# A change to a kernel

A Trainium2 kernel in raw Bass for eight cores. Each change is traced through the code before it is run; then its result is given, and at the end why.

## The inputs

From the reference program:

~~~python
kernel_name = 'mk_seq_postln_d1_jaxref_r8_28b925'
_drawn_inputs = setup_inputs
def setup_inputs(seed: int=0):
    np.random.seed(seed)
    _w = jnp.asarray
    def _L0_attn_setup():
        import math
        import jax, jax.numpy as jnp
        import numpy as np
        B, T, C, H = (8, 128, 128, 16)
        HD = C // H
        key = jax.random.key(seed)
        ks = jax.random.split(key, 7)
        return {'x': jax.random.normal(ks[0], (B, T, C), dtype=jnp.float32), 'Wattn': jax.random.normal(ks[1], (C, 3 * C), dtype=jnp.float32) * 0.02, 'battn': jax.random.normal(ks[2], (3 * C,), dtype=jnp.float32) * 0.02, 'Wproj': jax.random.normal(ks[3], (C, C), dtype=jnp.float32) * 0.02, 'bproj': jax.random.normal(ks[4], (C,), dtype=jnp.float32) * 0.02, 'embk': jax.random.normal(ks[5], (T, HD), dtype=jnp.float32) * 0.02, 'embv': jax.random.normal(ks[6], (T, HD), dtype=jnp.float32) * 0.02}
    _L0_attn_in = _L0_attn_setup()
    def _L0_ffn_setup():
        import jax, jax.numpy as jnp
        import numpy as np
        B, S, H, I, E_ROUTED, TOP_K = (8, 256, 128, 256, 8, 2)
        def _expert(x, Wg, Wu, Wd):
            return jax.nn.silu(x @ Wg.T) * (x @ Wu.T) @ Wd.T
        key = jax.random.key(seed)
        ks = jax.random.split(key, 9)
        s = 0.02
        return {'x': jax.random.normal(ks[0], (B, S, H), dtype=jnp.float32), 'Wg_s': jax.random.normal(ks[1], (I, H), dtype=jnp.float32) * s, 'Wu_s': jax.random.normal(ks[2], (I, H), dtype=jnp.float32) * s, 'Wd_s': jax.random.normal(ks[3], (H, I), dtype=jnp.float32) * s, 'Wg': jax.random.normal(ks[4], (E_ROUTED, I, H), dtype=jnp.float32) * s, 'Wu': jax.random.normal(ks[5], (E_ROUTED, I, H), dtype=jnp.float32) * s, 'Wd': jax.random.normal(ks[6], (E_ROUTED, H, I), dtype=jnp.float32) * s, 'Wr': jax.random.normal(ks[7], (E_ROUTED, H), dtype=jnp.float32) * s, 'rb': jnp.zeros((E_ROUTED,), dtype=jnp.float32)}
    _L0_ffn_in = _L0_ffn_setup()
    _d = {'L0_attn_x': _L0_attn_in['x'], 'L0_attn_Wattn': _L0_attn_in['Wattn'], 'L0_attn_battn': _L0_attn_in['battn'], 'L0_attn_Wproj': _L0_attn_in['Wproj'], 'L0_attn_bproj': _L0_attn_in['bproj'], 'L0_attn_embk': _L0_attn_in['embk'], 'L0_attn_embv': _L0_attn_in['embv'], 'L0_ffn_Wg_s': _L0_ffn_in['Wg_s'], 'L0_ffn_Wu_s': _L0_ffn_in['Wu_s'], 'L0_ffn_Wd_s': _L0_ffn_in['Wd_s'], 'L0_ffn_Wg': _L0_ffn_in['Wg'], 'L0_ffn_Wu': _L0_ffn_in['Wu'], 'L0_ffn_Wd': _L0_ffn_in['Wd'], 'L0_ffn_Wr': _L0_ffn_in['Wr'], 'L0_ffn_rb': _L0_ffn_in['rb']}
    _x0 = _d['L0_attn_x']
    _d['L0_attn_x'] = jax.random.normal(jax.random.fold_in(jax.random.key(seed), 1), (16, 256, 128), dtype=_x0.dtype)
    del _x0
    return _d
def setup_inputs(seed=0):
    import zlib
    import numpy as np
    out = dict(_drawn_inputs(seed))
    spreads = {'L0_ffn_rb': (0.0, 0.8)}
    factors = {'L0_attn_Wattn': 7.242,
     'L0_attn_battn': 8.0,
     'L0_attn_Wproj': 6.179,
     'L0_attn_bproj': 2.747,
     'L0_attn_embk': 8.0,
     'L0_attn_embv': 8.0,
     'L0_ffn_Wg_s': 6.703,
     'L0_ffn_Wu_s': 6.509,
     'L0_ffn_Wd_s': 6.449,
     'L0_ffn_Wg': 8.0,
     'L0_ffn_Wu': 8.0,
     'L0_ffn_Wd': 8.0,
     'L0_ffn_Wr': 8.0}
    for name, (base, spread) in spreads.items():
        noise = np.random.default_rng([zlib.crc32(name.encode()), seed]).standard_normal(out[name].shape)
        drawn = base * np.exp(spread * noise) if base else spread * noise
        out[name] = jnp.asarray(drawn.astype(out[name].dtype))
    for name, factor in factors.items():
        out[name] = (out[name] * factor).astype(out[name].dtype)
    return out
~~~

## The kernel

This version passes the check below. Parts that the changes do not touch are left out, as marked.

~~~python
from contextlib import ExitStack
import concourse.bass as bass
from concourse import mybir
ALU = mybir.AluOpType
ACT = mybir.ActivationFunctionType
AX = mybir.AxisListType
F32 = mybir.dt.float32
F16 = mybir.dt.float16
BF16 = mybir.dt.bfloat16
I32 = mybir.dt.int32
CORES = 8
P = 128
# ... lines 13 to 28 left out
def layer_norm_step(nc, dve, chain, base, src, src_ready, w, step):
    if step > 1:
        dve.wait_ge(chain, base + w.before(step))
# ... lines 32 to 39 left out
    elif step == 2:
        nc.vector.tensor_scalar(w.half, w.mean_var[:, :, 1], EPS, 0.5, ALU.add, ALU.mult).then_inc(chain, 1)
    elif step == 3:
        nc.vector.tensor_scalar(w.root.bitcast(I32), w.half.bitcast(I32), -0.5, w.ROOT_BITS, ALU.mult,
                                ALU.add).then_inc(chain, 1)
    elif step == 4:
        nc.vector.tensor_tensor(w.prod, w.half, w.root, ALU.mult).then_inc(chain, 1)
    elif step == 5:
        nc.vector.tensor_tensor(w.square, w.prod, w.root, ALU.mult).then_inc(chain, 1)
    elif step == 6:
        nc.vector.scalar_tensor_tensor(out=w.square, in0=w.square, scalar=-5.0 / 3.0, in1=w.square, op0=ALU.add,
                                       op1=ALU.mult).then_inc(chain, 1)
    elif step == 7:
        for to in (w.root, w.prod):
            nc.vector.scalar_tensor_tensor(out=to, in0=w.square, scalar=1.25, in1=to, op0=ALU.add,
                                           op1=ALU.mult).then_inc(chain, 1)
    elif step == 8:
        nc.vector.tensor_tensor(w.square, w.prod, w.root, ALU.mult).then_inc(chain, 1)
        nc.vector.tensor_scalar(w.half, w.root, -1.5 ** 3, None, ALU.mult).then_inc(chain, 1)
    elif step == 9:
        nc.vector.scalar_tensor_tensor(out=w.root, in0=w.square, scalar=-2.0 / 3.0, in1=w.half, op0=ALU.add,
                                       op1=ALU.mult).then_inc(chain, 1)
def layer_norm_apply(nc, dve, root_ready, value, dst, src, w, done):
    dve.wait_ge(root_ready, value)
    for i in range(w.rows):
        nc.vector.tensor_scalar(dst[:, i, :], src[:, i, :], w.mean_var[:, i, 0:1], w.root[:, i:i + 1], ALU.subtract,
                                ALU.mult).then_inc(done, 1)
def attention_and_experts(nc, x, first, Wkv, xT1, bv, Wp, bp, ekrows, evrows, Wup, Wdn, WrT, rb,
                          ident_in, masks_in, quad_mask_in, seld_in, causal_in, tri_in, out):
    B, T, C = x.shape
    D = C // H
    REL = T - P
    G = T // 8
    PAIRS = G // 2
    SCALE = 1.0 / float(D) ** 0.5
    QUADS = H // 4
    E1, I = Wup.shape[2], Wup.shape[3]
    E = E1 - 1
    TILES = B * T // P
    CH = T // P
# ... lines 80 to 86 stand in the diff
    assert B == 2 and C == P and T == 2 * P and D == 8 and I == 2 * P
    ctx = ExitStack()
    with ctx:
        def sem(name):
            return ctx.enter_context(nc.semaphore(name))
        def sb(name, shape, dt):
            return ctx.enter_context(nc.sbuf_tensor(name, shape, dt))
        xTh = sb("xTh", [P, TILES * P], F16)
        xTl = sb("xTl", [P, TILES * P], F16)
# ... lines 96 to 99 left out
        wrh = sb("wrh", [P, E], F16)
        wrl = sb("wrl", [P, E], F16)
        rb_bc = sb("rb_bc", [P, E], F32)
        tri = sb("tri", [P, E, E], F32)
# ... lines 104 to 106 left out
        sums = [sb(f"sums{n}", [P, G], F32) for n in range(B)]
        sums_turned = [sb(f"sums_turned{n}", [G, P], F32) for n in range(B)]
# ... lines 109 to 111 left out
        ln = [LayerNorm(sb, f"ln{n}", CH) for n in range(B)]
        ln2 = [LayerNorm(sb, f"ln2_{c}", CH) for c in range(B)]
# ... lines 114 to 120 stand in the diff
        rank = sb("rank", [P, CH, E], F32)
        weight = [sb(f"weight{c}", [P, CH, E1], F32) for c in range(B)]
        w32 = sb("w32", [P, 2, E1 * I], F32)
        wr32 = sb("wr32", [P, E], F32)
        first_in = sb("first_in", [P, T + C + 2], F32)
        wkv = sb("wkv", [P, 2 * C], F32)
        wq, wk, wv = first_in[:, T:T + C], wkv[:, 0:C], wkv[:, C:2 * C]
        bqk_col = first_in[:, T + C:T + C + 2]
        bks_col = sb("bks_col", [P, 1], F32)
        bv_bc = sb("bv_bc", [P, C], F32)
        bp_bc = sb("bp_bc", [P, C], F32)
        masks = sb("masks", [P, 2, P], F16)
        quad_mask = sb("quad_mask", [P, 32], F16)
        seld = sb("seld", [P, 8 * D], F16)
        causal_sel = sb("causal_sel", [P, P + 32], BF16)
# ... lines 136 to 142 stand in the diff
        xTb = [first_in[:, 0:T], sb("xTb1", [P, T], F32)]
        xb = [sb(f"xb{m}", [P, 2, C], F32) for m in range(B)]
        qs = [sb(f"qs{m}", [P, 2, T], F16) for m in range(B)]
        qbd = sb("qbd", [P, 2, G, P], F16)
        quads = sb("quads", [P, QUADS * (G * 32 + 2 * T)], F16)
        q_quad = quads[:, 0:QUADS * G * 32].rearrange("p (q g c) -> p q g c", q=QUADS, g=G)
        q_spread, k_spread = (quads[:, at:at + QUADS * T].rearrange("p (q t) -> p q t", q=QUADS)
# ... lines 150 to 157 stand in the diff
        WB = [P * (g // (G // 2) + 1) for g in range(G)]
        PB = [sum(WB[:g]) for g in range(G)]
        prob = sb("prob", [P, sum(WB)], F32)
        pt0 = sb("pt0", [P, G * P], F32)
        pt1 = sb("pt1", [P, G * P // 2], F32)
        z1 = sb("z1", [P, H // 4, T], F32)
        z2 = sb("z2", [P, H, 4, 16], F32)
        S = [ctx.enter_context(nc.psum_tensor(f"S{i}", [P, 512], F32)) for i in range(4)]
        TB = [ctx.enter_context(nc.psum_tensor(f"TB{i}", [P, 512], F32)) for i in range(3)]
        XB = ctx.enter_context(nc.psum_tensor("XB", [P, 512], F32))
        by_unit = qbd[:, :, :, :].rearrange("p a g c -> p (a g c)").bitcast(F32)
        acc = [by_unit[:, TOK * c:TOK * (c + 1)].rearrange("p (i c) -> p i c", i=CH) for c in range(0, 2)]
        res = [by_unit[:, TOK * c:TOK * (c + 1)].rearrange("p (i c) -> p i c", i=CH) for c in range(2, 4)]
        sg = [by_unit[:, TOK * i:TOK * (i + 1)] for i in range(4, 4 + HELD)]
        hid = [by_unit[:, TOK * i:TOK * (i + 1)] for i in range(4 + HELD, 4 + 2 * HELD)]
        hidh, hidl = ([quads[:, TOK * i:TOK * (i + 1)] for i in range(at, at + KEPT)] for at in (0, KEPT))
# ... lines 174 to 192 left out
        wkv_in = sem("wkv_in")
        bv_in = sem("bv_in")
        bp_in = sem("bp_in")
        masks_ready = sem("masks_ready")
# ... lines 197 to 200 left out
        ek_in = sem("ek_in")
# ... lines 202 to 207 left out
        warm_ready = sem("warm_ready")
        prob_zeroed = sem("prob_zeroed")
# ... lines 210 to 215 stand in the diff
        q_ready = sem("q_ready")
        k_ready = sem("k_ready")
# ... lines 218 to 232 stand in the diff
        q_spread_in = sem("q_spread_in")
        k_spread_in = sem("k_spread_in")
# ... lines 235 to 238 left out
        q2_done = sem("q2_done")
# ... lines 240 to 257 left out
        x1_done = sem("x1_done")
# ... lines 259 to 268 left out
        gate_done = sem("gate_done")
        rank_chain = sem("rank_chain")
# ... lines 271 to 279 left out
        eps_ready = sem("eps_ready")
# ... lines 281 to 285 left out
        ORDER = [15, 14, 13, 12, 11, 10, 1, 0, 9, 8, 3, 2, 7, 6, 5, 4]
# ... lines 287 to 289 left out
        GROUPS = [(28, 1), (28, 0), (24, 1), (24, 0), (20, 1), (20, 0), (0, 0), (16, 1), (16, 0), (4, 0), (12, 0),
# ... lines 291 to 294 left out
        BY_DVE = [[2, 4, 7, 9], [1, 3, 4, 5, 7, 9, 10]]
        BY_ACT = [[i for i in range(NG) if i not in by_dve] for by_dve in BY_DVE]
# ... lines 297 to 299 left out
        GP = G // 4
        PIECES = [3, 2, 0, 1]
        PIECE_AT = [0, 4, 6, 12]
# ... lines 303 to 308 left out
        def y_ready_wait(eng, n, i):
            eng.wait_ge(y_ready, n * len(Y_ORDER) + Y_ORDER.index(i) + 1)
        def y_out_wait(eng, n, i):
            if i in Y_ACT:
                eng.wait_ge(y_out_a, n * len(Y_ACT) + Y_ACT.index(i) + 1)
            else:
                eng.wait_ge(y_out_v, n * len(Y_DVE) + Y_DVE.index(i) + 1)
        def group_out_wait(eng, n, g):
            done, by = (tr_out_a, BY_ACT) if g in BY_ACT[n] else (tr_out_v, BY_DVE)
            eng.wait_ge(done, sum(map(len, by[:n])) + count(g, by[n]))
# ... lines 319 to 323 left out
        def by_head(part, g0, groups):
            return (qbd[:, part, g0:g0 + groups, :].rearrange("p g (h t) -> p g h t", h=H),
                    qs[0][:, part, 8 * g0:8 * (g0 + groups)].rearrange("p (g t) -> p g t", t=8).unsqueeze(2)
                    .broadcast_to([P, groups, H, 8]),
                    masks[:, 0, :].rearrange("p (h t) -> p h t", h=H).unsqueeze(1).broadcast_to([P, groups, H, 8]))
# ... lines 329 to 338 left out
        def _(sp):
            def spill_q(m):
                sp.wait_ge(qlo_done, m + 1)
                for a in range(2):
                    sp.dma_start(qd[m][a].rearrange("d h t -> h d t"),
                                 qs[m][:, a, 0:qd[m].shape[3]]).then_inc(q_spill[m], 16)
            def spread_q(m):
                sp.wait_ge(q_spill[m], 32)
                src = qd[m].rearrange("a d h t -> (a d) (h t)")
                sp.dma_start(q2rep[m][:, :, :].rearrange("p h t -> p (h t)"),
                             src.unsqueeze(1).broadcast_to([2 * D, 8, src.shape[1]])).then_inc(q2rep_in[m], 16)
# ... lines 350 to 368 left out
            def spread_rden(n):
                sp.wait_ge(rden_spill[n], 16)
                sp.dma_start(rden[n][:, :], rdend[n].unsqueeze(0).broadcast_to([D, H, T])).then_inc(y1_back[n], 16)
            def spill_y2(n):
                y_out_wait(sp, n, 2)
                y_out_wait(sp, n, 3)
                for quad in range(4):
                    at = slice(32 * quad, 32 * quad + 32)
                    sp.dma_start(y2d[n][quad, 0:32 * Z2_ROW].rearrange("(p f) -> p f", p=32),
                                 z2[at, :, :, :].rearrange("p h w j -> p (h w j)")).then_inc(y2_spill[n][quad // 2], 16)
# ... lines 379 to 381 left out
                    sp.dma_start(yT2[n][:, P * half:P * half + P].rearrange("p (w j) -> p w j", j=16),
                                 own_windows(n, half)).then_inc(y2_back[n], 16)
# ... lines 384 to 392 stand in the diff
            sp.dma_start(bv_bc[:, :], bv.partition_broadcast(P)).then_inc(bv_in, 16)
            sp.dma_start(ident[:, :], ident_in).then_inc(ident_ready, 16)
# ... lines 395 to 397 left out
            spill_quads(0, (qlo_done, 2), qs[1], q_quad_spill)
            spill_q(1)
            spill_quads(1, (klo_done, 2), ks[1], k_quad_spill)
# ... lines 401 to 424 left out
            for c in range(B):
                sp.wait_ge(fin_done, (c + 1) * CH)
                sp.dma_start(o[:, c * CH:c * CH + CH, :], res[c][:, :, :]).then_inc(stored, 16)
            sp.wait_ge(stored, 16 * B)
        @block.gpsimd
        def _(pool):
            for base, width in ((0, P), (PB[G // 2], 2 * P)):
                by_group = prob[:, base:base + G // 2 * width].rearrange("p (g w) -> p g w", w=width)
# ... lines 433 to 448 stand in the diff
                                        bp_bc[:, :].unsqueeze(1).broadcast_to([P, 2, C]), ALU.add).then_inc(xpb_done, 1)
            def low_half(i, hi, lo):
                pool.wait_ge(w32_in, 16 * (i + 1))
                nc.gpsimd.tensor_tensor(lo, w32[:, i % 2, :], hi, ALU.subtract).then_inc(w_lo_done, 1)
            def load_weights(i, src):
# ... lines 454 to 471 stand in the diff
                    pool.dma_start(wuph[:, w, :, :].rearrange("p e i -> p (e i)"),
# ... lines 473 to 477 left out
            pool.wait_ge(ev_in, 16)
# ... lines 479 to 484 stand in the diff
            pool.wait_ge(router_in, 3 * 16)
# ... lines 486 to 488 left out
            nc.gpsimd.tensor_tensor(wrl[:, :], wr32[:, :], wrh[:, :], ALU.subtract).then_inc(wr_done, 1)
# ... lines 490 to 493 left out
            pool.dma_start(wdnh[:, :, :, :].rearrange("p e a c -> p (e a c)"),
# ... lines 495 to 500 stand in the diff
                pool.wait_ge(hi_done, n + 1)
                nc.gpsimd.tensor_tensor(hidl[n % KEPT][:, :], hid[n % HELD][:, :], hidh[n % KEPT][:, :],
                                        ALU.subtract).then_inc(lo_done, 1)
# ... lines 504 to 506 left out
        def _(pe):
# ... lines 508 to 510 left out
            def project_q(m, bank_):
# ... lines 512 to 518 stand in the diff
                    last = nc.tensor.matmul(bank_[:, C * i:C * i + C], xTb[m][:, P * i:P * i + P], wv, start=True,
                                            stop=True)
                last.then_inc(v_ready, 1)
# ... lines 522 to 544 stand in the diff
            def by_token_wait(n, o):
                if n == 0 and o in (0, 2, 4, 8):
                    pe.wait_ge(sel_done, (0, 2, 4, 8).index(o) + 1)
                if o in PIECE_AT:
                    i = PIECE_AT.index(o)
                    if n or i >= 2:
                        pe.wait_ge(q2_done, 2 + i + 1 if n else i - 1)
            def scores(n, o):
# ... lines 553 to 556 left out
                elif n and o < 2:
                    pe.wait_ge(exp_done, n * PAIRS - 1 + o)
                elif n:
# ... lines 560 to 564 left out
                if n == 0:
# ... lines 566 to 570 left out
                    if o == 0:
                        pe.wait_ge(klo_done, n + 1)
# ... lines 573 to 575 left out
                else:
                    for a in range(2):
                        for quad in range(QUADS):
                            at = slice(32 * quad, 32 * quad + 32)
# ... lines 580 to 597 left out
            def turn(n, i):
                g0, blk = GROUPS[i]
                done = 1 + max(ORDER.index(g0 // 2), ORDER.index(g0 // 2 + 1))
                pe.wait_ge(exp_done, n * PAIRS + done)
# ... lines 602 to 607 left out
                for j in range(4):
                    at = PB[g0 + j] + P * blk
# ... lines 610 to 628 left out
            def relative(n, i, blk):
# ... lines 630 to 635 left out
                for jj in range(8):
                    j = 8 * (i - 2) + jj
                    for half in range(blk, 2):
                        for u in range(2):
                            w = slice(4 * u, 4 * u + 4)
                            at = 64 * half + 32 * u
# ... lines 642 to 648 left out
            def turn_sums(n):
                pe.wait_ge(rden_done, n + 1)
                nc.tensor.transpose(TB[2][0:G, 0:P], sums[n][:, :], ident[:, :]).then_inc(sums_ready, 1)
# ... lines 652 to 663 left out
            def turn_rows(n):
                pe.wait_ge(x1_done, 2 * n + 2)
# ... lines 666 to 668 left out
            def router(c):
                pe.wait_ge(xl_done, c + 1)
                pe.wait_ge(wr_done, 2)
                for t in range(c * CH, c * CH + CH):
                    o = LG[:, E * t:E * t + E]
                    xh, xl = xTh[:, P * t:P * t + P], xTl[:, P * t:P * t + P]
                    nc.tensor.matmul(o, xh, wrh[:, :], start=(t == c * CH), stop=False, skip_group_check=True)
# ... lines 676 to 680 left out
            project_q(0, XB[:, 0:T])
            project_k(0, S[3][:, 0:T])
            project_v(0, S[2])
            keep_warm(6)
            pe.wait_ge(seld_ready, 16)
            select(0)
            pe.wait_ge(qlo_done, 1)
# ... lines 688 to 694 stand in the diff
                if o == 2:
                    select(2)
# ... lines 697 to 757 left out
            def down(n):
# ... lines 759 to 761 left out
                elif n >= 2:
                    pe.wait_ge(acc_done, (n - 1 if n < B * E1 - 1 else n - 3) * CH)
# ... lines 764 to 780 left out
            for c in range(B):
                for e in range(E1):
# ... lines 783 to 789 left out
                    if c == 0 and e == PROJECT_AT:
                        project_out(1)
                    if c == 0 and e == TURN_AT:
# ... lines 793 to 796 left out
        def _(act):
            def bias_q(m):
                act.wait_ge(q_ready, m + 1)
# ... lines 800 to 813 stand in the diff
                if n and o in (0, 12):
                    act.wait_ge(tr_ready, n * NG - (2 if o == 0 else 0))
                W2 = 16 * (j + 1)
                for a in range(2):
                    g = 2 * j + a
                    last = nc.scalar.activation(prob[:, PB[g]:PB[g] + W2], bank(o, n)[:, 256 * a:256 * a + W2],
                                                ACT.Exp, bias=nmax[:, g:g + 1], accum_out=sums[n][:, g:g + 1])
                last.then_inc(exp_done, 1)
            def turned(n, i):
                g0, blk = GROUPS[i]
                act.wait_ge(tr_ready, n * NG + i + 1)
                dst = pt1[:, P * (g0 - G // 2):P * (g0 - G // 2) + 512] if blk else pt0[:, P * g0:P * g0 + 512]
# ... lines 826 to 840 left out
            def take_sums(n):
                act.wait_ge(sums_ready, n + 1)
                nc.scalar.activation(sums_turned[n][:, :], TB[2][0:G, 0:P], ACT.Copy).then_inc(sums_out, 1)
            def rows_hi(n):
                act.wait_ge(xturn_ready, n + 1)
# ... lines 846 to 853 stand in the diff
            bias_q(0)
            act.wait_ge(bks_ready, 1)
            bias_k(0, S[3][:, 0:T])
            bias_q(1)
            bias_k(1, XB[:, T:2 * T])
            act.wait_ge(prob_zeroed, 4)
            for n in range(B):
# ... lines 861 to 866 left out
                    if SLOT[n][i] is None:
                        turned(n, i)
# ... lines 869 to 874 stand in the diff
                    rows_hi(0)
                take_y(n, 2)
            def silu(n):
# ... lines 878 to 880 left out
                nc.scalar.activation(sg[n % HELD][:, :], GU[n % HELD][:, 0:TOK], ACT.Silu).then_inc(silu_done, 1)
# ... lines 882 to 886 left out
            for c in range(B):
                for n in range(c * UNITS, (c + 1) * UNITS):
                    silu(n)
                    if n == 2 * TURN_AT:
# ... lines 891 to 896 left out
            act.wait_ge(eps_ready, 1)
            nc.scalar.activation(root_warm[:, :], eps_col[:, :], ACT.Sqrt)
            act.wait_ge(ln2_chain, ln2[0].count() + ln2[1].before(2))
# ... lines 900 to 917 stand in the diff
                for quad in range(first_quad, first_quad + 2):
                    nc.vector.tensor_tensor(*by_quad_head(quad), ALU.mult).then_inc(quad_v, 1)
            def q_by_token(m, p):
                dve.wait_ge(q2rep_in[m], 16)
                nc.vector.tensor_tensor(*by_token(m, p), ALU.mult).then_inc(q2_done, 1)
            def take_selected(s):
                g = G - 4 * (s + 1)
                dve.wait_ge(sel_ready, s + 1)
                nc.vector.tensor_tensor(q2[0][:, g:g + 4, :], SEL[s][:, :].rearrange("p (g c) -> p g c", g=4),
                                        masks[:, 1, :].unsqueeze(1).broadcast_to([P, 4, P]), ALU.mult).then_inc(sel_done, 1)
            def maxima(n, o):
# ... lines 929 to 931 left out
                nc.vector.tensor_reduce(nmax[:, 2 * j:2 * j + 2],
                                        bank(o, n)[:, :].rearrange("p (a w) -> p a w", a=2)[:, :, 0:W2],
                                        AX.X, ALU.max, negate=True).then_inc(max_done, 1)
            def turned(n, i):
                g0, blk = GROUPS[i]
# ... lines 937 to 955 left out
            def normalise(n):
                dve.wait_ge(y1_back[n], 32)
                dve.wait_ge(y2_back[n], 32)
                nc.vector.tensor_tensor(yT2[n][:, :], yT1[n][:, :], yT2[n][:, :], ALU.add).then_inc(ysum_done, 1)
                dve.wait_ge(ysum_done, n + 1)
                nc.vector.tensor_tensor(yT1[n][:, :], yT2[n][:, :], rden[n][:, :], ALU.mult).then_inc(yT_done, 1)
            def first_norm_step(n, step):
                if step == 0:
                    dve.wait_ge(proj_ready, n + 1)
                    dve.wait_ge(xpb_done, n + 1)
                    nc.vector.tensor_tensor(xpb[n][:, :, :], rows, xpb[n][:, :, :], ALU.add).then_inc(residual_done, 1)
# ... lines 967 to 971 left out
            def rows_lo(n):
                dve.wait_ge(xh_done, n + 1)
                nc.vector.tensor_tensor(xTl[:, n * T:n * T + T], XB[:, 0:T], xTh[:, n * T:n * T + T],
                                        ALU.subtract).then_inc(xl_done, 1)
            def add_bias(c):
                dve.wait_ge(logit_ready, c + 1)
                nc.vector.tensor_tensor(logit[:, c * CH:c * CH + CH, :],
                                        LG[:, E * CH * c:E * CH * (c + 1)].rearrange("p (t e) -> p t e", e=E),
                                        rb_bc[:, :].unsqueeze(1).broadcast_to([P, CH, E]), ALU.add).then_inc(logit_done, 1)
# ... lines 981 to 983 left out
            nc.vector.memset(eps_col[:, :], EPS).then_inc(eps_ready, 1)
            nc.vector.memset(nmax[:, :], 0.0).then_inc(nmax_ready, 1)
            for m in range(B):
                nc.vector.memset(v1[m][:, :, :, D:32], 0.0).then_inc(v_rest_ready, 1)
# ... lines 988 to 1001 stand in the diff
            take_v(0, S[2])
# ... lines 1003 to 1014 stand in the diff
                if o == 15:
                    q_by_token(1, PIECES[0])
# ... lines 1017 to 1019 left out
            invert(0)
            maxima(1, 0)
# ... lines 1022 to 1034 stand in the diff
            for i in BY_DVE[1]:
                if SLOT[1][i] is None:
# ... lines 1037 to 1039 left out
            for step in range(LayerNorm.STEPS + 2):
                first_norm_step(0, step)
# ... lines 1042 to 1044 left out
            def hidden(n):
# ... lines 1046 to 1048 left out
                nc.vector.tensor_tensor(hid[n % HELD][:, :], sg[n % HELD][:, :], GU[n % HELD][:, TOK:2 * TOK],
                                        ALU.mult).then_inc(hid_done, 1)
            def add(n):
                c, e = n // E1, n % E1
                dve.wait_ge(down_ready, n + 1)
                if e == 0:
                    dve.wait_ge(rank_chain, (c + 1) * RANK)
                    dve.wait_ge(ones_done, 2)
                    dve.wait_ge(x1_done, 2 * c + 2)
                for i in range(CH):
                    if e:
                        dve.wait_ge(acc_done, (n - 1) * CH + i + 1)
                    nc.vector.scalar_tensor_tensor(out=acc[c][:, i, :], in0=down_bank(n)[:, P * i:P * i + P],
                                                   scalar=weight[c][:, i, e:e + 1], in1=acc[c][:, i, :],
                                                   op0=ALU.mult, op1=ALU.add).then_inc(acc_done, 1)
            def rank_step(c, step):
                mine = gate[:, c * CH:c * CH + CH, :].unsqueeze(3).broadcast_to([P, CH, E, E])
# ... lines 1066 to 1090 stand in the diff
                if step < LayerNorm.STEPS:
                    layer_norm_step(nc, dve, ln2_chain, c * ln2[0].count(), acc[c],
                                    lambda i: (acc_done, (c + 1) * SUMS - CH + i + 1), ln2[c], step)
                else:
                    layer_norm_apply(nc, dve, ln2_chain, (c + 1) * ln2[0].count(), res[c], acc[c], ln2[c], fin_done)
            def between(n, slot):
                c, e = n // E1, n % E1
                at = 3 * e + slot
                if at == 1:
                    add_bias(c)
# ... lines 1101 to 1107 stand in the diff
                        for step in range(2 * first, min(2 * first + 2, LayerNorm.STEPS + 2)):
                            first_norm_step(1, step)
                    if at == 3 * TURN_AT:
                        rows_lo(1)
                if c == 1:
                    first = at - (3 * (LAG - 1) + 1)
                    if 0 <= first <= LayerNorm.STEPS:
                        finish_step(0, first)
            for c in range(B):
                for e in range(E1):
# ... lines 1118 to 1120 left out
                    if n >= LAG and not c * E1 <= n < c * (E1 + FLUSH):
                        add(n - LAG)
# ... lines 1123 to 1125 left out
                for n in range((c + 1) * E1 - LAG, (c + 1) * E1 - LAG + (FLUSH, LAG)[c]):
                    add(n)
            for step in range(2):
                finish_step(1, step)
# ... lines 1130 to 1136 stand in the diff
            for name, (shape, dtype) in inputs.items()}
    out = nc.dram_tensor("out_0", inputs["x"][0], F32, kind="ExternalOutput").ap()
    attention_and_experts(nc, *args.values(), out)
    return nc
def kernel(L0_attn_x, L0_attn_Wattn, L0_attn_battn, L0_attn_Wproj, L0_attn_bproj, L0_attn_embk,
# ... lines 1142 to 1148 left out
    B, T, C = x.shape
    mine = B // CORES
    E = L0_ffn_Wr.shape[0]
# ... lines 1152 to 1164 left out
    by_head = (p[None, :] // 8 == p[:, None] // 8)
    by_token = (p[None, :] % 8 == p[:, None] % 8)
    masks = np.concatenate([by_head, by_token], 1).astype(np.float16)
# ... lines 1168 to 1184 left out
    for core in range(CORES):
# ... lines 1186 to 1192 left out
~~~

## The check

Each version is built for the chip and then run in the instruction-level simulator with its race detector on. The run must end, and the outputs must be finite and agree with the reference within bounds. A version can fail by a data race, a semaphore race, a deadlock, NaN or inf, wrong values, a read of memory that it has not written, or a refusal by the build. The simulator fills memory that was never written with NaN and refuses most reads of bytes that still belong to an earlier tile.

## Change 1, to the kernel above

~~~diff
--- before.py
+++ after.py
@@ -80,7 +80,7 @@
     TOK = T
     UNITS = 2 * E1
     SUMS = E1 * CH
-    RANK = 7
+    RANK = 8
     LAG, KEPT = 4, 10
     HELD = 5
     FLUSH = 1
@@ -114,7 +114,9 @@
         eps_col = sb("eps_col", [P, 1], F32)
         std = sb("std", [P, CH], F32)
         root_warm = sb("root_warm", [P, 1], F32)
+        silu_warm = sb("silu_warm", [P, 1], F32)
         logit = sb("logit", [P, TILES, E], F32)
+        half_turn = sb("half_turn", [P, TILES, E], F32)
         gate = sb("gate", [P, TILES, E], F32)
         gt = sb("gt", [P, CH, E, E], F32)
         eq = sb("eq", [P, CH, E, E], F32)
@@ -136,7 +138,6 @@
         warm = sb("warm", [P, P], BF16)
         ESW = T + 8
         ek32 = sb("ek32", [P, ESW], F32)
-        ekd = sb("ekd", [P, ESW], F32)
         ekh = sb("ekh", [P, ESW], F16)
         ekl = sb("ekl", [P, ESW], F16)
         evw = sb("evw", [P, 2, 16, 8, D], F32)
@@ -150,8 +151,6 @@
                               for at in (QUADS * G * 32, QUADS * (G * 32 + T)))
         q2rep = [sb("q2rep0", [P, H, T // 2], F16), sb("q2rep1", [P, H, T], F16)]
         q2 = [sb(f"q2_{m}", [P, G, P], F16) for m in range(B)]
-        qf = sb("qf", [P, T], F32)
-        kf = sb("kf", [P, T], F32)
         ks = [sb(f"ks{m}", [P, 2, T], F16) for m in range(B)]
         v1 = [sb(f"v1_{m}", [P, 2, H, 32], F32) for m in range(B)]
         nmax = sb("nmax", [P, G], F32)
@@ -210,6 +209,7 @@
         v_rest_ready = sem("v_rest_ready")
         nmax_ready = sem("nmax_ready")
         bks_ready = sem("bks_ready")
+        wk_scaled = sem("wk_scaled")
         ek_ready = sem("ek_ready")
         w_lo_done = sem("w_lo_done")
         wr_done = sem("wr_done")
@@ -218,15 +218,11 @@
         qhi_done = sem("qhi_done")
         qlo_done = sem("qlo_done")
         khi_done = sem("khi_done")
-        qf_done = sem("qf_done")
-        kf_done = sem("kf_done")
         klo_done = sem("klo_done")
         v_ready = sem("v_ready")
         v_done = sem("v_done")
         qbdh_v = sem("qbdh_by_vector")
         qbdl_v = sem("qbdl_by_vector")
-        qbdh_p = sem("qbdh_by_pool")
-        qbdl_p = sem("qbdl_by_pool")
         quad_v = sem("quads_by_vector")
         q_quad_spill = sem("q_quad_spill")
         k_quad_spill = sem("k_quad_spill")
@@ -384,9 +380,9 @@
             def load_xb(n):
                 sp.dma_start(xb[n][:, :, :], x[n].rearrange("(i p) c -> p i c", p=P)).then_inc(xb_in[n], 16)
             sp.dma_start(first_in[:, :], first).then_inc(xT_in[0], 16)
+            sp.dma_start(masks[:, :, :].rearrange("p a s -> p (a s)"), masks_in).then_inc(masks_ready, 16)
             sp.dma_start(wkv[:, :], Wkv).then_inc(wkv_in, 16)
             sp.dma_start(ek32[:, :], ekrows).then_inc(ek_in, 16)
-            sp.dma_start(masks[:, :, :].rearrange("p a s -> p (a s)"), masks_in).then_inc(masks_ready, 16)
             sp.dma_start(seld[:, :], seld_in).then_inc(seld_ready, 16)
             sp.dma_start(xTb[1][:, :], xT1).then_inc(xT_in[1], 16)
             sp.dma_start(causal_sel[:, :], causal_in).then_inc(causal_ready, 16)
@@ -433,16 +429,6 @@
                 for part in range(2):
                     g = part * G // 4
                     nc.gpsimd.memset(by_group[:, g:g + G // 4, width - P + 8 * g + 16:width], 0.0).then_inc(prob_zeroed, 1)
-            pool.wait_ge(ek_in, 16)
-            nc.gpsimd.tensor_tensor(ekd[:, :], ek32[:, :], ek32[:, 0:1].broadcast_to([P, ESW]), ALU.subtract).then_inc(ek_ready, 1)
-            pool.wait_ge(ek_ready, 2)
-            nc.gpsimd.tensor_copy(ekh[:, :], ekd[:, :]).then_inc(ek_ready, 1)
-            pool.wait_ge(ek_ready, 3)
-            nc.gpsimd.tensor_tensor(ekl[0:64, :], ekd[0:64, :], ekh[0:64, :], ALU.subtract).then_inc(ek_ready, 1)
-            def q_lo(p):
-                nc.gpsimd.tensor_tensor(*by_head(1, p * GP, GP), ALU.mult).then_inc(qbdl_p, 1)
-            def q_hi(p):
-                nc.gpsimd.tensor_tensor(*by_head(0, p * GP, GP), ALU.mult).then_inc(qbdh_p, 1)
             def residual(n):
                 pool.wait_ge(xb_in[n], 16)
                 nc.gpsimd.tensor_tensor(xpb[n][:, :, :], xb[n][:, :, :],
@@ -454,18 +440,6 @@
                 if i >= 2:
                     pool.wait_ge(w_lo_done, i - 1)
                 pool.dma_start(w32[:, i % 2, :], src).then_inc(w32_in, 16)
-            pool.wait_ge(kf_done, 1)
-            nc.gpsimd.tensor_tensor(ks[0][:, 1, :], kf[:, :], ks[0][:, 0, :], ALU.subtract).then_inc(klo_done, 1)
-            pool.wait_ge(masks_ready, 16)
-            pool.wait_ge(qlo_done, 1)
-            q_lo(PIECES[1])
-            pool.wait_ge(qf_done, 1)
-            nc.gpsimd.tensor_tensor(qs[1][:, 1, :], qf[:, :], qs[1][:, 0, :], ALU.subtract).then_inc(qlo_done, 1)
-            pool.wait_ge(kf_done, 2)
-            nc.gpsimd.tensor_tensor(ks[1][:, 1, :], kf[:, :], ks[1][:, 0, :], ALU.subtract).then_inc(klo_done, 1)
-            for p in PIECES[2:]:
-                q_lo(p)
-                q_hi(p)
             def load_up():
                 load_weights(0, Wup[:, 0, :, :].rearrange("p e i -> p (e i)"))
                 for w in range(2):
@@ -479,6 +453,7 @@
             load_up()
             pool.wait_ge(bp_in, 16)
             residual(0)
+            pool.wait_ge(q2_done, 2 + len(PIECES))
             pool.wait_ge(wup_hi_in[0], 16)
             low_half(0, wuph[:, 0, :, :].rearrange("p e i -> p (e i)"),
                      wupl[:, 0, :, :].rearrange("p e i -> p (e i)"))
@@ -495,6 +470,7 @@
                            Wdn.rearrange("p e a c -> p (e a c)")).then_inc(wdn_hi_in, 16)
             load_weights(2, Wdn.rearrange("p e a c -> p (e a c)"))
             pool.wait_ge(wdn_hi_in, 16)
+            pool.wait_ge(x1_done, 2)
             low_half(2, wdnh[:, :, :, :].rearrange("p e a c -> p (e a c)"),
                      wdnl[:, :, :, :].rearrange("p e a c -> p (e a c)"))
             def low(n):
@@ -512,7 +488,7 @@
                 pe.wait_ge(xT_in[m], 16)
                 nc.tensor.matmul(bank_, wq, xTb[m][:, :], start=True, stop=True).then_inc(q_ready, 1)
             def project_k(m, bank_):
-                pe.wait_ge(wkv_in, 16)
+                pe.wait_ge(wk_scaled, 1)
                 nc.tensor.matmul(bank_, wk, xTb[m][:, :], start=True, stop=True).then_inc(k_ready, 1)
             def project_v(m, bank_):
                 for i in range(2):
@@ -522,23 +498,18 @@
             def select(s):
                 g = G - 4 * (s + 1)
                 if s == 3:
-                    pe.wait_ge(qf_done, 1)
-                    pe.wait_ge(kf_done, 2)
+                    pe.wait_ge(qlo_done, 2)
+                    pe.wait_ge(klo_done, 2)
                 for a in range(2):
-                    if a == 0:
-                        pe.wait_ge(qbdh_v, min(s, 2) + 1)
-                    elif s < 2:
-                        pe.wait_ge(qbdl_v, s + 1)
-                    else:
-                        pe.wait_ge(qbdl_p, 1)
+                    pe.wait_ge((qbdh_v, qbdl_v)[a], min(s, 2) + 1)
                     last = nc.tensor.matmul(SEL[s][64 * a:64 * a + 64, :], seld[:, :],
                                             qbd[:, a, g:g + 4, :].rearrange("p g c -> p (g c)"),
                                             start=True, stop=True, tile_position=(0, 64 * a))
                 last.then_inc(sel_ready, 1)
             def by_head_wait(n, o):
                 if n == 0 and o in PIECE_AT[2:]:
-                    pe.wait_ge(qbdh_p, PIECE_AT.index(o) - 1)
-                    pe.wait_ge(qbdl_p, PIECE_AT.index(o))
+                    pe.wait_ge(qbdh_v, PIECE_AT.index(o) + 2)
+                    pe.wait_ge(qbdl_v, PIECE_AT.index(o) + 2)
                 elif n and o == 0:
                     pe.wait_ge(quad_v, QUADS)
                     pe.wait_ge(k_spread_in, 4 * 16)
@@ -688,7 +659,7 @@
             project_q(1, XB[:, 0:T])
             project_k(1, XB[:, T:2 * T])
             pe.wait_ge(khi_done, 1)
-            pe.wait_ge(ek_ready, 4)
+            pe.wait_ge(ek_ready, 3)
             pe.wait_ge(causal_ready, 16)
             for o in range(PAIRS):
                 scores(0, o)
@@ -800,14 +771,9 @@
                 if m:
                     act.wait_ge(k_ready, m + 1)
                 nc.scalar.activation(qs[m][:, 0, :], XB[:, 0:T], ACT.Identity, bias=bqk_col[:, 0:1]).then_inc(qhi_done, 1)
-                if m:
-                    nc.scalar.activation(qf[:, :], XB[:, 0:T], ACT.Identity, bias=bqk_col[:, 0:1]).then_inc(qf_done, 1)
             def bias_k(m, kb):
                 act.wait_ge(k_ready, m + 1)
-                if m:
-                    act.wait_ge(klo_done, m)
-                for to, done in ((ks[m][:, 0, :], khi_done), (kf[:, :], kf_done)):
-                    nc.scalar.activation(to, kb, ACT.Identity, bias=bks_col[:, 0:1], scale=SCALE).then_inc(done, 1)
+                nc.scalar.activation(ks[m][:, 0, :], kb, ACT.Identity, bias=bks_col[:, 0:1]).then_inc(khi_done, 1)
             def exps(n, o):
                 j = ORDER[o]
                 act.wait_ge(max_done, n * PAIRS + o + 1)
@@ -846,8 +812,8 @@
                 nc.scalar.activation(xTh[:, n * T:n * T + T], XB[:, 0:T], ACT.Copy).then_inc(xh_done, 1)
             def gates(c):
                 act.wait_ge(logit_done, c + 1)
-                nc.scalar.activation(gate[:, c * CH:c * CH + CH, :], logit[:, c * CH:c * CH + CH, :],
-                                     ACT.Sigmoid).then_inc(gate_done, 1)
+                nc.scalar.activation(half_turn[:, c * CH:c * CH + CH, :], logit[:, c * CH:c * CH + CH, :], ACT.Tanh,
+                                     scale=0.5).then_inc(gate_done, 1)
             act.wait_ge(nmax_ready, 1)
             nc.scalar.activation(nmax[:, 0:1], nmax[:, 0:1], ACT.Exp)
             act.wait_ge(xT_in[0], 16)
@@ -869,6 +835,9 @@
                 if n == 0:
                     exps(1, 0)
                     exps(1, 1)
+                else:
+                    act.wait_ge(eps_ready, 1)
+                    nc.scalar.activation(silu_warm[:, :], eps_col[:, :], ACT.Silu)
                 take_y(n, 0)
                 take_sums(n)
                 if n:
@@ -900,18 +869,28 @@
             nc.scalar.activation(std[:, :], ln2[1].mean_var[:, :, 1], ACT.Sqrt, bias=eps_col[:, 0:1]).then_inc(std_done, 1)
         @block.vector
         def _(dve):
-            def split_q_lo():
-                dve.wait_ge(qhi_done, 1)
-                nc.vector.scalar_tensor_tensor(out=qs[0][:, 1, :], in0=XB[:, 0:T], scalar=bqk_col[:, 0:1],
-                                               in1=qs[0][:, 0, :], op0=ALU.add, op1=ALU.subtract).then_inc(qlo_done, 1)
+            def split_lo(to, hi, bank_, bias, done):
+                nc.vector.scalar_tensor_tensor(out=to, in0=bank_, scalar=bias, in1=hi, op0=ALU.add,
+                                               op1=ALU.subtract).then_inc(done, 1)
+            def split_q_lo(m):
+                dve.wait_ge(qhi_done, m + 1)
+                if m:
+                    dve.wait_ge(khi_done, m + 1)
+                split_lo(qs[m][:, 1, :], qs[m][:, 0, :], XB[:, 0:T], bqk_col[:, 0:1], qlo_done)
+            def split_k_lo(m, kb):
+                dve.wait_ge(khi_done, m + 1)
+                split_lo(ks[m][:, 1, :], ks[m][:, 0, :], kb, bks_col[:, 0:1], klo_done)
             def take_v(m, vb):
                 dve.wait_ge(v_ready, m + 1)
                 nc.vector.tensor_tensor(v1[m][:, :, :, 0:D],
                                         vb[:, 0:2 * C].rearrange("p (b h d) -> p b h d", b=2, h=H),
                                         bv_bc[:, :].rearrange("p (h d) -> p h d", h=H).unsqueeze(1)
                                         .broadcast_to([P, 2, H, D]), ALU.add).then_inc(v_done, 1)
-            def q_hi(p):
-                nc.vector.tensor_tensor(*by_head(0, p * GP, GP), ALU.mult).then_inc(qbdh_v, 1)
+            def q_by_head(g0, groups):
+                nc.vector.tensor_tensor(*by_head(0, g0, groups), ALU.mult).then_inc(qbdh_v, 1)
+                if g0 == G - 4:
+                    dve.wait_ge(qlo_done, 1)
+                nc.vector.tensor_tensor(*by_head(1, g0, groups), ALU.mult).then_inc(qbdl_v, 1)
             def quads(first_quad):
                 dve.wait_ge(q_spread_in, 4 * 16)
                 dve.wait_ge(quad_mask_ready, 16)
@@ -988,14 +967,18 @@
             nc.vector.memset(ekl[64:P, :], 0.0).then_inc(ek_ready, 1)
             dve.wait_ge(xT_in[0], 16)
             nc.vector.tensor_scalar(bks_col[:, :], bqk_col[:, 1:2], SCALE, None, ALU.mult).then_inc(bks_ready, 1)
+            dve.wait_ge(wkv_in, 16)
+            nc.vector.tensor_scalar(wk, wk, SCALE, None, ALU.mult).then_inc(wk_scaled, 1)
+            dve.wait_ge(ek_in, 16)
+            nc.vector.tensor_scalar(ekh[:, :], ek32[:, :], ek32[:, 0:1], None, ALU.subtract).then_inc(ek_ready, 1)
+            split_q_lo(0)
             dve.wait_ge(masks_ready, 16)
-            dve.wait_ge(qhi_done, 1)
-            split_q_lo()
-            for s in range(2):
-                nc.vector.tensor_tensor(*by_head(0, G - 4 * (s + 1), 4), ALU.mult).then_inc(qbdh_v, 1)
-                if s == 0:
-                    dve.wait_ge(qlo_done, 1)
-                nc.vector.tensor_tensor(*by_head(1, G - 4 * (s + 1), 4), ALU.mult).then_inc(qbdl_v, 1)
+            q_by_head(G - 4, 4)
+            split_k_lo(0, S[3][:, 0:T])
+            q_by_head(G - 8, 4)
+            dve.wait_ge(ek_ready, 2)
+            nc.vector.scalar_tensor_tensor(out=ekl[0:64, :], in0=ek32[0:64, :], scalar=ek32[0:64, 0:1], in1=ekh[0:64, :],
+                                           op0=ALU.subtract, op1=ALU.subtract).then_inc(ek_ready, 1)
             take_selected(0)
             take_selected(1)
             dve.wait_ge(bv_in, 16)
@@ -1003,12 +986,15 @@
             for o in range(PAIRS):
                 maxima(0, o)
                 if o == 0:
-                    q_hi(PIECES[1])
+                    split_q_lo(1)
+                    split_k_lo(1, XB[:, T:2 * T])
+                if o in (0, 3, 8):
+                    q_by_head(GP * PIECES[1 + (0, 3, 8).index(o)], GP)
                 if o == 2:
                     take_selected(2)
                 if o == 5:
                     take_selected(3)
-                if o in (4, 8):
+                if o in (4, 9):
                     q_by_token(0, PIECES[2 if o == 4 else 3])
                 if o in (11, 13):
                     quads(0 if o == 11 else 2)
@@ -1022,13 +1008,13 @@
             q_by_token(1, PIECES[1])
             maxima(1, 1)
             take_v(1, XB)
+            q_by_token(1, PIECES[2])
+            q_by_token(1, PIECES[3])
             take_y(0, 1)
             for o in range(2, PAIRS):
                 maxima(1, o)
                 if o == 2:
                     take_y(0, 3)
-                if o in (3, 5):
-                    q_by_token(1, PIECES[o // 2 + 1])
                 for i in BY_DVE[1]:
                     if SLOT[1][i] == o:
                         turned(1, i)
@@ -1066,25 +1052,29 @@
                 other = gate[:, c * CH:c * CH + CH, :].unsqueeze(2).broadcast_to([P, CH, E, E])
                 if step == 0:
                     dve.wait_ge(gate_done, c + 1)
+                    nc.vector.tensor_scalar(gate[:, c * CH:c * CH + CH, :], half_turn[:, c * CH:c * CH + CH, :], 0.5, 0.5,
+                                            ALU.mult, ALU.add).then_inc(rank_chain, 1)
+                elif step == 1:
+                    dve.wait_ge(rank_chain, c * RANK + 1)
                     nc.vector.tensor_tensor(gt[:, :, :, :], other, mine, ALU.is_gt).then_inc(rank_chain, 1)
-                elif step == 1:
+                elif step == 2:
                     nc.vector.tensor_tensor(eq[:, :, :, :], other, mine, ALU.is_equal).then_inc(rank_chain, 1)
-                elif step == 2:
-                    dve.wait_ge(rank_chain, c * RANK + 2)
+                elif step == 3:
+                    dve.wait_ge(rank_chain, c * RANK + 3)
                     nc.vector.tensor_tensor(eq[:, :, :, :], eq[:, :, :, :],
                                             tri[:, :, :].unsqueeze(1).broadcast_to([P, CH, E, E]),
                                             ALU.mult).then_inc(rank_chain, 1)
-                elif step == 3:
-                    dve.wait_ge(rank_chain, c * RANK + 3)
-                    nc.vector.tensor_tensor(gt[:, :, :, :], gt[:, :, :, :], eq[:, :, :, :], ALU.add).then_inc(rank_chain, 1)
                 elif step == 4:
                     dve.wait_ge(rank_chain, c * RANK + 4)
-                    nc.vector.tensor_reduce(rank[:, :, :], gt[:, :, :, :], AX.X, ALU.add).then_inc(rank_chain, 1)
+                    nc.vector.tensor_tensor(gt[:, :, :, :], gt[:, :, :, :], eq[:, :, :, :], ALU.add).then_inc(rank_chain, 1)
                 elif step == 5:
                     dve.wait_ge(rank_chain, c * RANK + 5)
-                    nc.vector.tensor_scalar(rank[:, :, :], rank[:, :, :], 1.5, None, ALU.is_lt).then_inc(rank_chain, 1)
+                    nc.vector.tensor_reduce(rank[:, :, :], gt[:, :, :, :], AX.X, ALU.add).then_inc(rank_chain, 1)
                 elif step == 6:
                     dve.wait_ge(rank_chain, c * RANK + 6)
+                    nc.vector.tensor_scalar(rank[:, :, :], rank[:, :, :], 1.5, None, ALU.is_lt).then_inc(rank_chain, 1)
+                elif step == 7:
+                    dve.wait_ge(rank_chain, c * RANK + 7)
                     nc.vector.tensor_tensor(weight[c][:, :, 1:E1], rank[:, :, :], gate[:, c * CH:c * CH + CH, :],
                                             ALU.mult).then_inc(rank_chain, 1)
             def finish_step(c, step):
@@ -1101,7 +1091,7 @@
                 if 4 <= at < 4 + RANK:
                     rank_step(c, at - 4)
                 if c == 0:
-                    if at == 3 * PROJECT_AT - 2:
+                    if at == 3 * PROJECT_AT - 1:
                         normalise(1)
                     first = at - (3 * PROJECT_AT + 1)
                     if 0 <= first < 6:
@@ -1130,7 +1120,7 @@
             dve.wait_ge(std_done, 1)
             nc.vector.reciprocal(ln2[1].root, std[:, :]).then_inc(root_done, 1)
             layer_norm_apply(nc, dve, root_done, 1, res[1], acc[1], ln2[1], fin_done)
-PROJECT_AT, TURN_AT = 6, 8
+PROJECT_AT, TURN_AT = 4, 8
 def build_program(inputs):
     nc = bass.Bass("TRN2", target_bir_lowering=False)
     args = {name: nc.dram_tensor(f"in_{name}", shape, mybir.dt.from_np(dtype), kind="ExternalInput").ap()
~~~

### Trace

1. Hunks in order.
 - RANK 7→8.
 - New `silu_warm`, `half_turn`; `ekd`, `qf`, `kf` removed.
 - New `wk_scaled`; `qf_done`, `kf_done`, `qbdh_p`, `qbdl_p` removed.
 - `masks` DMA moved earlier on SP.
 - Pool: the ek chain, `q_lo`/`q_hi` and the low halves of k and q leave; waits on `q2_done` 6 and `x1_done` 2 are added.
 - PE: `project_k` waits `wk_scaled`; new counts in `select` and `by_head_wait`; `ek_ready` 4→3.
 - ACT: the qf/kf copies and the wait on `klo_done` leave; `scale=SCALE` leaves; Tanh into `half_turn`; a Silu warm-up.
 - DVE: `split_lo`, `q_by_head`, scaling of `wk`, ekh/ekl, q2 pieces moved, rank chain of 8 steps, `normalise(1)` at `3 * PROJECT_AT - 1`.
 - PROJECT_AT 6→4.

2. `wk` in place. Writer: DMA of `wkv`, then DVE `wait_ge(wkv_in, 16)` and `tensor_scalar(wk, wk, SCALE...)`, inc `wk_scaled`. Reader: `project_k` waits 1. Does `project_v` now lack a wait for `wkv`? It follows `project_k(0)` on PE, whose `wk_scaled` implies the DMA landed; `wv` is columns C:2C, untouched by the scaling. Input and output coincide element for element, so the Trainium skill's warning on partly overlapping operands in 2×_2P does not apply. The bias is `bks_col` = SCALE·b, so k·SCALE + b·SCALE is unchanged in value. Closed.

3. ek chain. DVE memset of `ekl[64:P]` gives 1, `ekh` gives 2, then `wait_ge(ek_ready, 2)` and `ekl[0:64]` gives 3; PE waits 3. All increments come from one engine. `ek32` is covered by `ek_in`. The result is (ek32−ek0)−ekh, as before. All inputs start at partition 0, so no quadrant mismatch arises.

4. `bks_col` is written by DVE and read by DVE as a pointer scalar in `split_k_lo(0)`. The Trainium skill says a Vector engine read-after-write of a [P,1] scalar needs a semaphore. Is there one? ACT waits `bks_ready` 1 before `bias_k(0)`, which increments `khi_done`, and `split_k_lo` waits `khi_done` m+1. Ordered through ACT. `bqk_col` comes by DMA under `xT_in[0]`.

5. PSUM bank XB. ACT `bias_q(0)` reads it, `qhi_done` 1, then DVE `split_q_lo(0)` reads it, `qlo_done` 1, and PE waits `qlo_done` 1 before `project_q(1, XB)`. Meanwhile ACT goes to S[3], then `bias_q(1)` waits q_ready 2 and k_ready 2. For m=1, could DVE read XB[:,0:T] while ACT reads XB[:,T:2T] in the same bank? `split_q_lo(1)` has `if m: dve.wait_ge(khi_done, m + 1)`, so both ACT reads are over. The next visible PE write that needs these reads finished is guarded in `select(3)` by `qlo_done` 2 and `klo_done` 2. Each instruction has one PSUM tensor input. Closed.

6. Bank S[3]. DVE reads it after `khi_done` 1, giving `klo_done` 1. `scores(0,0)` contains `pe.wait_ge(klo_done, n + 1)`, hence later score banks come after it. The targets of `keep_warm` and `SEL` are in lines left out; before the change ACT's second read of S[3] was equally unguarded against them until `klo_done`, so the exposure has the same window of PE instructions. The definitions themselves cannot be tested here.

7. qlo/klo consumers. `spill_q(m)` waits `qlo_done` m+1; `spill_quads` waits 2. DVE now makes both increments in order (0 then 1). `qs[0]` low half read by `by_head(1)`: `q_by_head(G-4, 4)` has g0=28 and waits `qlo_done` 1; later calls follow it.

8. by-head counts. G=32, GP=8. Calls: 28..31 →1, 24..27 →2, o=0: 8·2=16..23 →3, o=3: 0..7 →4, o=8: 8..15 →5, for both sems. `select(0)` waits 1, `select(1)` 2, `select(2)` 3, `select(3)` 3 with groups 16..19, present. Scores o=4 and o=5 (pairs 11, 10, groups 20–23) come after select(2) at o=2, which waited 3. `by_head_wait`: o=6 index 2 →4, groups 0..3; o=12 index 3 →5, groups 8..15. All match.

9. Deadlock in the first phase? DVE order: split_q_lo(0), 28..31, split_k_lo(0), 24..27, ekl, take_selected 0 and 1. PE `select(0)` needs count 1 only; `select(1)` 2; both precede DVE's wait. `maxima(0,0)` needs scores(0,0), needing ek_ready 3, klo 1, khi 1: all before. After it, `split_q_lo(1)` needs ACT's m=1 biases, fed by projections issued before the scores. ACT no longer waits on klo, so no cycle. Score 6 needs work at DVE o=3 and `q2_done` 1 at o=4; score 12 needs count 5 at o=8 and `q2_done` 2 at o=9. The first two are below 6, the last two below 12.

10. q2 pieces for batch 1: o=15 →3, PIECES[1] →4, PIECES[2] →5, PIECES[3] →6. PE waits 2+i+1 = 3..6. `q2rep_in[1]` is waited inside `q_by_token`. `q2[1]` is a separate buffer. Moving earlier only advances the supply.

11. Pool waits. `q2_done` ≥ 2+4 = 6, the exact final total. What does DVE need from Pool to get there? Zeroed prob comes before `load_up`. `load_up` uses indices 0 and 1, with no `w_lo_done` wait. `x1_done` 2 before `low_half(2)`: the batch-0 norm needs `xpb_done` 1, from `residual(0)`, earlier on Pool. No visible cycle. The place of `residual(1)` is in lines left out; it is needed only for batch 1, later than `x1_done` 2.

12. Silu warm-up: ACT waits `eps_ready` 1, reads `eps_col`, writes `silu_warm`, read by no printed line. Harmless. SBUF: two small buffers come, three [P,~T] fp32 buffers go.

13. Gates. Tanh(0.5·logit) →`half_turn`, then `0.5·h + 0.5` equals sigmoid. Do ties or order change? Logits spread by a few units, where sigmoid is far from saturation in fp32; rounding near 1e-7 could flip only near-equal experts. Chain: gate 1; wait 1, gt 2; eq 3; wait 3, tri 4; wait 4, sum 5; wait 5, reduce 6; wait 6, is_lt 7; wait 7, weight 8. `add` at e==0 waits (c+1)·8. For c=1 base is 8: last wait 15, final 16.

14. Placement. Rank steps at = 4..11, the last at e=3 slot 2. `add(0)` runs at n=4; for c=1 `add(9)` runs at n=13, e=4. Both after at=11, so DVE never waits on its own later work.

15. PROJECT_AT=4: `normalise(1)` at at=11 (e=3), `project_out(1)` on PE at e=4. Does DVE at e=3 need PE work queued behind `project_out(1)`? There is no `add` at e=3; hidden units 6 and 7 belong to e=3. The exact PE lines are left out, but the old pair (e=5, e=6) had the same distance of one iteration. Inputs `y1_back[1]`, `y2_back[1]` come from take_y and rden, with ACT's before the silu loop. `first_norm_step(1)` runs at at=13..18, twelve steps, ending before `rows_lo(1)` at 24 and `turn_rows(1)` at e=8. Where the projection bank lies is left out; the wait for `yT_done` would order it behind DVE's `add_bias(0)`.

16. Weighing. Every visible count meets its total and no cycle appears. The riskiest new access is DVE's read of XB beside ACT's read of the same bank, closed by `dve.wait_ge(khi_done, m + 1)`. Residual risk lies in unseen bank assignments around the earlier projection. The forecast is a pass.

Verdict before the run: it passes the check (chance of passing: 86 in 100).

### Result

The version passed the check. It also gave the right result on a Trainium2 chip.

## Why change 1 passed

A near version failed with a data race:

~~~text
PsumBankConflict: PSUM bank conflict (core 0): DVE READ(XB) and the earlier Activation READ(XB) both use PSUM bank 7, partitions 0-31, and nothing orders them: the earlier instruction is Activation instruction #5 and engine DVE is only synchronized with Activation instructions through #4.
Prior Instruction I-1791 : ACT Activation out=[dt.float16@ks1_set:[[512, 128], [1, 256]]] in=[dt.float32@XB_set+256:[[512, 128], [1, 256]], dt.float32@bks_col_set:[[1, 128], [1, 1]], 1, 0] func=ActivationFunctionType.Identity  update:S[khi_done]++1
[cut]
~~~

From that version to this one:

~~~diff
--- before.py
+++ after.py
@@ -875,4 +875,6 @@
             def split_q_lo(m):
                 dve.wait_ge(qhi_done, m + 1)
+                if m:
+                    dve.wait_ge(khi_done, m + 1)
                 split_lo(qs[m][:, 1, :], qs[m][:, 0, :], XB[:, 0:T], bqk_col[:, 0:1], qlo_done)
             def split_k_lo(m, kb):
~~~

The change gives DVE a new PSUM read for batch 1. With a wait on `qhi_done` alone, `split_q_lo(1)` could read `XB[:, 0:T]` while ACT's `bias_k(1, XB[:, T:2 * T])` reads the other half of the same bank.

The PSUM page of the Trainium skill states the deciding rule. A ScalarE read and a VectorE read of one bank and quadrant at once collide, even on disjoint columns. The simulator's message applies the same rule.

ACT issues `bias_q(1)` and then `bias_k(1, ...)`. A wait on `qhi_done` 2 covers only the first of these. The added `dve.wait_ge(khi_done, m + 1)` under `if m:` waits for count 2, so both ACT reads of `XB` have completed.

The near version lacks exactly those two lines. Its message names the ACT instruction that writes `ks1_set` from `XB_set+256` and updates `khi_done`, which is `bias_k(1, ...)`. It says DVE is synchronized only through #4, which is likely `bias_q(1)`. The DVE reader is likely `split_q_lo(1)`, because `split_k_lo(1, ...)` already waits for `khi_done` 2.

Batch 0 needs no such wait. Its k bank is `S[3]`, and ACT returns to `XB` only after `q_ready` 2. PE produces that count after waiting for `qlo_done` 1.

The trace in hindsight. The forecast was right. Step 5 decided it: it asked whether DVE could read `XB[:,0:T]` beside ACT's read of `XB[:,T:2T]`, and closed this with the `khi_done` wait that the near version lacks. Step 6 rested on left-out `SEL` and `keep_warm` banks, step 11 on the unprinted place of `residual(1)`, and step 15 on the left-out projection bank, PE order and STEPS. Step 13's "few units" for the logit spread was a guess. For this version the pass settles the order, bank and deadlock doubts in the simulator, and the expert choice on the tested inputs. The chip run separately gave the right result.

To carry over. When a PSUM read moves to another engine, check that it is ordered after every earlier read by the old engine of any column in that bank and quadrant, not only the read of the same columns.
